# Moving the split of the up-projection weights to the Scalar engine, reordering the setup work on three engines, and regrouping the convolution matmuls so they start before the low parts are ready

A Trainium2 kernel in raw Bass, reviewed for correctness before it was run.

## The reference

~~~python
import numpy as np
import jax
import jax.numpy as jnp
def _softmax(x, axis=-1):
    return jax.nn.softmax(x, axis=axis)
def _gelu(x):
    return jax.nn.gelu(x, approximate=True)
def _silu(x):
    return jax.nn.silu(x)
def _sigmoid(x):
    return jax.nn.sigmoid(x)
def _layernorm(x, axis=-1, eps=1e-05):
    m = jnp.mean(x, axis=axis, keepdims=True)
    v = jnp.var(x, axis=axis, keepdims=True)
    return (x - m) / jnp.sqrt(v + eps)
def _scatter_add(tgt, idx, src, axis=0):
    return tgt.at[idx].add(src)
def _segment_sum(src, seg, n):
    return jax.ops.segment_sum(src, seg, n)
kernel_name = 'mk_adaln_ffn_d2_seqx_r8_4b042a'
def setup_inputs(seed: int=0):
    np.random.seed(seed)
    _w = jnp.asarray
    def _rec_inputs():
        import jax
        import jax.numpy as jnp
        _rk = jax.random.key(seed)
        x = 0.0001734 + 0.8201 * jax.random.normal(jax.random.fold_in(_rk, 1), (64, 32, 512), jnp.float32)
        _lenS = 32 - jax.random.randint(jax.random.fold_in(_rk, 7), (64,), 0, max(1, 32 // 4) + 1, jnp.int32)
        _lenS2 = 32 - jax.random.randint(jax.random.fold_in(_rk, 8), (64,), 0, max(1, 32 // 4) + 1, jnp.int32)
        itok_B_0_7 = jax.random.randint(jax.random.fold_in(_rk, 11), (64,), 0, 8, jnp.int32)
        itok_B_2182_4065 = jax.random.randint(jax.random.fold_in(_rk, 13), (64,), 2182, 4066, jnp.int32)
        itok_B_8_3872 = jax.random.randint(jax.random.fold_in(_rk, 14), (64,), 8, 3873, jnp.int32)
        return (x, itok_B_0_7, itok_B_2182_4065, itok_B_8_3872, _lenS)
    x, itok_B_0_7, itok_B_2182_4065, itok_B_8_3872, _lenS = _rec_inputs()
    def _L0_cond_setup():
        import jax, jax.numpy as jnp
        import numpy as np
        SESSION_CHANNELS = [128, 160, 192, 224, 240, 248, 252, 32]
        N_SESS = len(SESSION_CHANNELS)
        B, MAX_C, MAX_T = (16, 32, 512)
        HID, N_SRC = (64, 32)
        key = jax.random.key(seed)
        ks = jax.random.split(key, 7)
        session_ids = jax.random.randint(ks[0], (B,), 0, N_SESS)
        chan_table = jnp.asarray(SESSION_CHANNELS)
        channel_counts = chan_table[session_ids]
        seq_lens = jax.random.randint(ks[1], (B,), MAX_T // 2, MAX_T + 1)
        x = jax.random.normal(ks[2], (B, MAX_C, MAX_T), jnp.float32)
        cmask = (jnp.arange(MAX_C)[None, :] < channel_counts[:, None]).astype(x.dtype)
        tmask = (jnp.arange(MAX_T)[None, :] < seq_lens[:, None]).astype(x.dtype)
        x = x * cmask[:, :, None] * tmask[:, None, :]
        lim1 = 1.0 / np.sqrt(MAX_C)
        W_sess = jax.random.uniform(ks[3], (N_SESS, MAX_C, HID), jnp.float32, -lim1, lim1)
        b_sess = jax.random.uniform(ks[4], (N_SESS, HID), jnp.float32, -lim1, lim1)
        lim2 = 1.0 / np.sqrt(HID)
        W2 = jax.random.uniform(ks[5], (HID, N_SRC), jnp.float32, -lim2, lim2)
        b2 = jax.random.uniform(ks[6], (N_SRC,), jnp.float32, -lim2, lim2)
        return dict(x=x, session_ids=session_ids, channel_counts=channel_counts, seq_lens=seq_lens, W_sess=W_sess, b_sess=b_sess, W2=W2, b2=b2)
    _L0_cond_all = _L0_cond_setup()
    _L0_cond_in = {k: v for k, v in _L0_cond_all.items() if k in ('W_sess', 'b_sess', 'W2', 'b2')}
    del _L0_cond_all
    def _L0_ffn_setup():
        import jax, jax.numpy as jnp
        import numpy as np
        NUM_EXPERTS = 8
        TOP_K = 2
        RANK = 16
        LORA_ALPHA = 32
        SCALING = LORA_ALPHA / RANK
        key = jax.random.key(seed)
        ks = jax.random.split(key, 6)
        B, S, D_IN, D_OUT = (4, 256, 512, 512)
        x = jax.random.normal(ks[0], (B, S, D_IN), dtype=jnp.float32)
        W_base = jax.random.normal(ks[1], (D_OUT, D_IN), dtype=jnp.float32) * 0.02
        b_base = jax.random.normal(ks[2], (D_OUT,), dtype=jnp.float32) * 0.02
        W_router = jax.random.normal(ks[3], (NUM_EXPERTS, D_IN), dtype=jnp.float32) * 0.02
        A = jax.random.normal(ks[4], (NUM_EXPERTS, RANK, D_IN), dtype=jnp.float32) * 0.02
        Bm = jax.random.normal(ks[5], (D_OUT, RANK), dtype=jnp.float32) * 0.02
        Bm = jnp.broadcast_to(Bm, (NUM_EXPERTS, D_OUT, RANK)) * jnp.arange(1, NUM_EXPERTS + 1, dtype=jnp.float32)[:, None, None] * 0.2
        return {'x': x, 'W_base': W_base, 'b_base': b_base, 'W_router': W_router, 'A': A, 'B': Bm}
    _L0_ffn_all = _L0_ffn_setup()
    _L0_ffn_in = {k: v for k, v in _L0_ffn_all.items() if k in ('W_base', 'b_base', 'W_router', 'A', 'B')}
    del _L0_ffn_all
    def _L1_cond_setup():
        import math
        import jax, jax.numpy as jnp
        import numpy as np
        H, N, B, L = (32, 64, 16, 512)
        DT_MIN, DT_MAX = (0.001, 0.1)
        def _get_kernel(log_dt, C, log_A_real, A_imag, length):
            Cc = C[..., 0] + 1j * C[..., 1]
            dt = jnp.exp(log_dt)
            A = -jnp.exp(log_A_real) + 1j * A_imag
            dtA = A * dt[:, None]
            P = dtA[:, :, None] * jnp.arange(length, dtype=jnp.float32)
            Cs = Cc * (jnp.exp(dtA) - 1.0) / A
            K = 2.0 * jnp.einsum('hn,hnl->hl', Cs, jnp.exp(P)).real
            return K
        key = jax.random.key(seed)
        ks = jax.random.split(key, 6)
        u = jax.random.normal(ks[0], (B, H, L), dtype=jnp.float32)
        length = jax.random.randint(ks[1], (B,), 0, L)
        log_dt = jax.random.uniform(ks[2], (H,), dtype=jnp.float32) * (math.log(DT_MAX) - math.log(DT_MIN)) + math.log(DT_MIN)
        C = jax.random.normal(ks[3], (H, N, 2), dtype=jnp.float32)
        log_A_real = jnp.log(0.5 * jnp.ones((H, N), dtype=jnp.float32))
        A_imag = math.pi * jnp.broadcast_to(jnp.arange(N, dtype=jnp.float32), (H, N))
        D = jax.random.normal(ks[4], (H,), dtype=jnp.float32)
        return {'u': u, 'length': length, 'log_dt': log_dt, 'C': C, 'log_A_real': log_A_real, 'A_imag': A_imag, 'D': D}
    _L1_cond_all = _L1_cond_setup()
    _L1_cond_in = {k: v for k, v in _L1_cond_all.items() if k in ('log_dt', 'C', 'log_A_real', 'A_imag', 'D')}
    del _L1_cond_all
    def _L1_ffn_setup():
        import jax, jax.numpy as jnp
        import numpy as np
        B, L, H, Dh, M = (4, 256, 16, 32, 128)
        D = H * Dh
        key = jax.random.key(seed)
        kx, ku, kd, kp = jax.random.split(key, 4)
        x = jax.random.normal(kx, (B, L, D), dtype=jnp.float32)
        up = jax.random.normal(ku, (H, Dh, M), dtype=jnp.float32)
        down = jax.random.normal(kd, (H, M, Dh), dtype=jnp.float32)
        perm = jax.random.permutation(kp, D)
        return {'x': x, 'up': up, 'down': down, 'perm': perm}
    _L1_ffn_all = _L1_ffn_setup()
    _L1_ffn_in = {k: v for k, v in _L1_ffn_all.items() if k in ('up', 'down', 'perm')}
    del _L1_ffn_all
    return {'x': x, 'itok_B_0_7': itok_B_0_7, 'itok_B_2182_4065': itok_B_2182_4065, 'itok_B_8_3872': itok_B_8_3872, '_lenS': _lenS, 'L0_cond_W_sess': _L0_cond_in['W_sess'], 'L0_cond_b_sess': _L0_cond_in['b_sess'], 'L0_cond_W2': _L0_cond_in['W2'], 'L0_cond_b2': _L0_cond_in['b2'], 'L0_ffn_W_base': _L0_ffn_in['W_base'], 'L0_ffn_b_base': _L0_ffn_in['b_base'], 'L0_ffn_W_router': _L0_ffn_in['W_router'], 'L0_ffn_A': _L0_ffn_in['A'], 'L0_ffn_B': _L0_ffn_in['B'], 'L1_cond_log_dt': _L1_cond_in['log_dt'], 'L1_cond_C': _L1_cond_in['C'], 'L1_cond_log_A_real': _L1_cond_in['log_A_real'], 'L1_cond_A_imag': _L1_cond_in['A_imag'], 'L1_cond_D': _L1_cond_in['D'], 'L1_ffn_up': _L1_ffn_in['up'], 'L1_ffn_down': _L1_ffn_in['down'], 'L1_ffn_perm': _L1_ffn_in['perm']}
def reference(x, itok_B_0_7, itok_B_2182_4065, itok_B_8_3872, _lenS, L0_cond_W_sess, L0_cond_b_sess, L0_cond_W2, L0_cond_b2, L0_ffn_W_base, L0_ffn_b_base, L0_ffn_W_router, L0_ffn_A, L0_ffn_B, L1_cond_log_dt, L1_cond_C, L1_cond_log_A_real, L1_cond_A_imag, L1_cond_D, L1_ffn_up, L1_ffn_down, L1_ffn_perm):
    import jax
    import jax.numpy as jnp
    def _L0_cond_ref(x, session_ids, channel_counts, seq_lens, W_sess, b_sess, W2, b2):
        import jax, jax.numpy as jnp
        import numpy as np
        SESSION_CHANNELS = [128, 160, 192, 224, 240, 248, 252, 32]
        N_SESS = len(SESSION_CHANNELS)
        B, MAX_C, MAX_T = (16, 32, 512)
        HID, N_SRC = (64, 32)
        cmask = (jnp.arange(x.shape[1])[None, :] < channel_counts[:, None]).astype(x.dtype)
        xm = x * cmask[:, :, None]
        W = W_sess[session_ids]
        b = b_sess[session_ids]
        h = jnp.einsum('bct,bch->bht', xm, W) + b[:, :, None]
        h = jax.nn.gelu(h, approximate=False)
        out = jnp.einsum('bht,hs->bst', h, W2) + b2[None, :, None]
        tmask = (jnp.arange(x.shape[2])[None, :] < seq_lens[:, None]).astype(x.dtype)
        return out * tmask[:, None, :]
    def _L0_ffn_ref(x, W_base, b_base, W_router, A, B):
        import jax, jax.numpy as jnp
        import numpy as np
        NUM_EXPERTS = 8
        TOP_K = 2
        RANK = 16
        LORA_ALPHA = 32
        SCALING = LORA_ALPHA / RANK
        bs, seq, d_in = x.shape
        T = bs * seq
        xf = x.reshape(T, d_in)
        base = xf @ W_base.T + b_base
        logits = xf @ W_router.T
        rw, sel = jax.lax.top_k(logits, TOP_K)
        rw = jax.nn.softmax(rw, axis=-1)
        onehot = jax.nn.one_hot(sel, NUM_EXPERTS, dtype=rw.dtype)
        w = jnp.einsum('tk,tke->te', rw, onehot)
        h = jnp.einsum('td,erd->ter', xf, A)
        lora = jnp.einsum('ter,te,eor->to', h, w, B) * SCALING
        return (base + lora).reshape(bs, seq, -1)
    def _L1_cond_ref(u, length, log_dt, C, log_A_real, A_imag, D):
        import math
        import jax, jax.numpy as jnp
        import numpy as np
        H, N, B, L = (32, 64, 16, 512)
        DT_MIN, DT_MAX = (0.001, 0.1)
        def _get_kernel(log_dt, C, log_A_real, A_imag, length):
            Cc = C[..., 0] + 1j * C[..., 1]
            dt = jnp.exp(log_dt)
            A = -jnp.exp(log_A_real) + 1j * A_imag
            dtA = A * dt[:, None]
            P = dtA[:, :, None] * jnp.arange(length, dtype=jnp.float32)
            Cs = Cc * (jnp.exp(dtA) - 1.0) / A
            K = 2.0 * jnp.einsum('hn,hnl->hl', Cs, jnp.exp(P)).real
            return K
        Bq, Hq, Lq = u.shape
        mask = (jnp.arange(Lq) < length[:, None]).astype(u.dtype)
        u_m = u * mask[:, None, :]
        kernel = _get_kernel(log_dt, C, log_A_real, A_imag, Lq)
        n = 2 * Lq
        k_f = jnp.fft.rfft(kernel, n=n)
        u_f = jnp.fft.rfft(u_m, n=n)
        y = jnp.fft.irfft(u_f * k_f, n=n)[..., :Lq]
        y = y + u_m * D[:, None]
        return y * mask[:, None, :]
    def _L1_ffn_ref(x, up, down, perm):
        import jax, jax.numpy as jnp
        import numpy as np
        B, L, H, Dh, M = (4, 256, 16, 32, 128)
        D = H * Dh
        b, l, Dm = x.shape
        h, d = (up.shape[0], up.shape[1])
        unperm = jnp.argsort(perm)
        t = x.reshape(b * l, Dm)
        t = t[:, perm]
        t = t.reshape(b * l, h, d)
        t = jnp.einsum('bhd,hdm->bhm', t, up)
        t = jax.nn.gelu(t, approximate=False)
        t = jnp.einsum('bhm,hmd->bhd', t, down)
        t = t.reshape(b * l, h * d)
        t = t[:, unperm]
        out = t.reshape(b, l, Dm)
        return out
    x = x + _L0_ffn_ref(_L0_cond_ref(x, itok_B_0_7, _lenS, itok_B_2182_4065, L0_cond_W_sess, L0_cond_b_sess, L0_cond_W2, L0_cond_b2), L0_ffn_W_base, L0_ffn_b_base, L0_ffn_W_router, L0_ffn_A, L0_ffn_B)
    x = x + _L1_ffn_ref(_L1_cond_ref(x, itok_B_8_3872, L1_cond_log_dt, L1_cond_C, L1_cond_log_A_real, L1_cond_A_imag, L1_cond_D), L1_ffn_up, L1_ffn_down, L1_ffn_perm)
    return x
_drawn_inputs = setup_inputs
def setup_inputs(seed=0):
    import zlib
    import numpy as np
    out = dict(_drawn_inputs(seed))
    spreads = {'L1_cond_log_A_real': (-0.6931471824645996, 0.2)}
    factors = {'L0_cond_b_sess': 2.978, 'L0_ffn_W_router': 6.667, 'L0_ffn_A': 4.08, 'L0_ffn_B': 4.627}
    for name, (base, spread) in spreads.items():
        noise = np.random.default_rng([zlib.crc32(name.encode()), seed]).standard_normal(out[name].shape)
        drawn = base * np.exp(spread * noise) if base else spread * noise
        out[name] = jnp.asarray(drawn.astype(out[name].dtype))
    for name, factor in factors.items():
        out[name] = (out[name] * factor).astype(out[name].dtype)
    return out
~~~

## The kernel before

This version passed the check below.

Parts that the change does not touch are left out, as marked.

~~~python
from contextlib import ExitStack
import concourse.bass as bass
from concourse import mybir
P = 128
ALU = mybir.AluOpType
ACT = mybir.ActivationFunctionType
F32 = mybir.dt.float32
F16 = mybir.dt.float16
BF16 = mybir.dt.bfloat16
I32 = mybir.dt.int32
AX_X = mybir.AxisListType.X
ROUND = 1.5 * 2.0 ** 23
LOG2E = 1.4426950408889634
LN2_HI, LN2_LO = 0.693359375, -2.12194440e-4
EXP_COEFFS = [1 / 5040, 1 / 720, 1 / 120, 1 / 24, 1 / 6, 1 / 2, 1.0]
TWO_PI_PARTS = (6.28125, 1.9340515136718750e-3, 1.2556660176e-6)
HALF_PI = 1.5707963267948966
PI_BELOW = 3.1415925
BIG = 3.0e38
def adaln_ffn_kernel(nc, x, x_steps, sess_id, sess_chan_by4, seq_len, conv_len, w_sess, b_sess, w2, b2, w_base_t, b_base_c,
                     low_router_t, lora_b_t, log_dt, c_ri, log_a_re, a_im, d_skip, up, down, perm_c, perm_h, out):
    B, C, T = x.shape
    NS, _, HID = w_sess.shape
    NE = low_router_t.shape[1] - P
    RANK = P // NE
    NST = a_im.shape[1]
    NH, DH, M = up.shape
    KC = T // P
    NT = B * C // T
    TOK = T
    BPG = P // C
    NG = B // BPG
    GPT = NG // NT
    BPT = B // NT
    PAIRS = BPT // 2
    LR = P + NE
    CPQ = C // 4
    NA = 2
    CPA = C // NA
    TOKA = CPA * B
    HQ = NH // 4
    KLEN = T + P
    NI, NJ = 16, 32
    NL = NJ + 2 * NI
    k_rev = nc.dram_tensor("k_rev", [C, 2, KLEN], F16, kind="Internal")
    y_rows = [nc.dram_tensor(f"y_rows{a}", [2 * T, TOKA], F16, kind="Internal") for a in range(NA)]
    out_rows = out.rearrange("a t g h b -> (a t) (g h b)")
    with ExitStack() as ctx:
        def sb(name, shape, dt=F32):
            return ctx.enter_context(nc.sbuf_tensor(name, shape, dt))
        def sem(name):
            return ctx.enter_context(nc.semaphore(name))
# ... lines 53 to 56 left out
        quad_int = sb("quad_int", [P, 1], I32)
        low_half = sb("low_half", [P, 1])
        quad_of_p = sb("quad_of_p", [P, 1])
        chan_of_p = sb("chan_of_p", [P, 1])
# ... lines 61 to 87 left out
        lmask = sb("lmask", [P, KC, B])
        wb_hi = sb("wb_hi", [P, KC, T], F16)
        wb_lo = sb("wb_lo", [P, KC, T], BF16)
        ar_hi = sb("ar_hi", [P, KC, LR], F16)
        ar_lo = sb("ar_lo", [P, KC, LR], BF16)
        b_hi = sb("b_hi", [P, T], F16)
        b_lo = sb("b_lo", [P, T], BF16)
        bb_col = sb("bb_col", [P, KC])
        up_st = sb("up_st", [P, NH, M], F16)
        down_sb = sb("down_sb", [P, NH, DH])
        perm_sb = sb("perm_sb", [P, KC], I32)
# ... lines 99 to 115 left out
        u = sb("u", [P, 2, KC, C, BPT])
        u_hi = sb("u_hi", [P, KC, C, B], F16)
        u_lo = sb("u_lo", [P, KC, C, B], BF16)
        toep_0 = sb("toep_0", [P, 8, 2, T], F16)
        spare = toep_0[:, :, :, :].rearrange("p n two t -> p (n two t)").bitcast(F32)
        wb_t = spare[:, 0:KC * T].rearrange("p (k t) -> p k t", k=KC)
        up_t = spare[:, KC * T:KC * T + NH * M].rearrange("p (h m) -> p h m", h=NH)
        spare = u_lo[:, :, :, :].rearrange("p k c b -> p (k c b)").bitcast(F32)
        ar_t = spare[:, 0:KC * LR].rearrange("p (k n) -> p k n", k=KC)
        b_t = spare[:, KC * LR:KC * LR + T]
        kz = sb("kz", [C, NST + 1])
        kc = sb("kc", [C, NST, 2])
# ... lines 128 to 150 left out
        zeros = sb("zeros", [C, 2, P], F16)
        def toep(h, part):
            if h < C // 4:
                t = toep_0[:, h]
# ... lines 155 to 157 left out
            else:
                t = x_sb[:, h - C // 2, :].bitcast(F16).rearrange("p (two l) -> p two l", two=2)
            return t if part is None else t[:, part, :] if part == 0 else t[:, part, :].bitcast(BF16)
        y32 = w_raw[:, :, :].rearrange("p n h -> p (n h)").rearrange("p (n c k b) -> p n c k b", n=2, c=2, k=KC)
        def y_part(quarter, part):
            if quarter % 2 == 1:
                return c0_lo[:, part].bitcast(F16)
            t = w_bd[:, :, :, :].rearrange("p n b h -> p (n b h)").bitcast(F16)
            return t.rearrange("p (two k n) -> p two k n", two=2, k=KC)[:, part]
        def y_pair(n, part):
            j = n % (CPQ // 2)
            return y_part(n // (CPQ // 2), part)[:, :, 2 * B * j:2 * B * (j + 1)].rearrange("p k (c b) -> p c k b", c=2)
        def stacked(a, h):
            if a == 0:
                return toep(h, None).rearrange("p two l -> p (two l)")
            t = (w_bd[:, :, :, :].rearrange("p n b h -> p (n b h)"), None, tables[:, 0:2048], tables[:, 2048:4096])[h // 4]
            if h // 4 == 1:
                t = (wb_hi, wb_lo)[h % 4 // 2].rearrange("p k t -> p (k t)").bitcast(F16)
                return t[:, TOKA * (h % 2):TOKA * (h % 2 + 1)]
            return t.bitcast(F16)[:, TOKA * (h % 4):TOKA * (h % 4 + 1)]
        hid1 = hid0
        ot = u[:, :, :, :, :].rearrange("p a k h b -> p (a k h b)").rearrange("p (n t) -> p n t", t=TOKA)
        bank = [ctx.enter_context(nc.psum_tensor(f"bank{i}", [P, 512], F32)) for i in range(8)]
# ... lines 181 to 193 left out
        s_x = [sem(f"s_x{i}") for i in range(NG)]
        s_wb = sem("s_wb")
        s_ar = sem("s_ar")
        s_bb = sem("s_bb")
        s_kin = sem("s_kin")
        s_l1 = sem("s_l1")
        s_upd = sem("s_upd")
        s_dbc = sem("s_dbc")
        s_cst = sem("s_cst")
        s_idn = sem("s_idn")
        s_z0 = sem("s_z0")
        s_row = sem("s_row")
# ... lines 206 to 214 left out
        s_cl = sem("s_cl")
        s_wh = sem("s_wh")
        s_wl = sem("s_wl")
        s_up = sem("s_up")
        s_ul = sem("s_ul")
        s_fd = [sem(f"s_fd{i}") for i in range(2)]
        s_ff = [sem(f"s_ff{i}") for i in range(2)]
# ... lines 222 to 235 left out
        s_xt = [sem(f"s_xt{g}") for g in range(NT)]
        s_uf = sem("s_uf")
        s_yh = sem("s_yh")
        s_cd = sem("s_cd")
# ... lines 240 to 273 left out
        sess_even_odd = sess_id.rearrange("(one b) -> one b", one=1)
        regions = ((slice(0, NJ), offs[:, 2:3], offs[:, 3:4]), (slice(NJ, NJ + NI), -PI_BELOW, PI_BELOW),
                   (slice(NJ + NI, NL), -PI_BELOW - HALF_PI, PI_BELOW - HALF_PI))
        re, im = k4[:, 0, 0, :], k4[:, 1, 0, :]
        em1, ex, exm2 = ks[:, 6, 0:NST], ks[:, 7, 0:NST], ks[:, 3, 0:NST]
# ... lines 279 to 283 left out
        def _(sp):
# ... lines 285 to 295 left out
            for i in range(GPT, 2 * GPT):
                sp.dma_start(x_sb[:, i, :], xg[i]).then_inc(s_x[i], 16)
            sp.dma_start(wb_t, w_base_t.rearrange("(k p) o -> p k o", p=P)).then_inc(s_wb, 16)
            sp.dma_start(b_t, lora_b_t).then_inc(s_wb, 16)
            sp.dma_start(bb_col[:, :], b_base_c).then_inc(s_bb, 16)
            sp.dma_start(clen_sb[:, :], conv_len.rearrange("(one b) -> one b", one=1).broadcast_to([P, B])).then_inc(s_clen, 16)
# ... lines 302 to 305 left out
            def load_steps(g):
                if g >= 2:
                    sp.wait_ge(s_res[g - 2], 32)
                    sp.wait_ge(s_ul, KC * (g - 1))
                sp.dma_start(u[:, g % 2].rearrange("p k h b -> p k (h b)"),
                             x_steps[g].rearrange("(k p) h b -> p k (h b)", p=P)).then_inc(s_xt[g], 16)
# ... lines 312 to 322 left out
                sp.dma_start(x_sb[:, i, :], xg[i]).then_inc(s_x[i], 16)
            for r in range(4):
                sp.dma_start(up_t[DH * r:DH * (r + 1)], up.rearrange("h d m -> d h m")).then_inc(s_upd, 16)
            sp.dma_start(down_sb[:, :, :], down.rearrange("h m d -> m h d")).then_inc(s_l1, 16)
            store_result(0)
            load_steps(2)
            store_result(1)
            load_steps(3)
            sp.dma_start(k_rev[:, :, T:KLEN], zeros[:, :, :]).then_inc(s_kr, 16)
            sp.wait_ge(s_ks, 1)
            for part in range(2):
                sp.dma_start(k_rev[:, part, 0:T].rearrange("h (i j) -> i h j", j=NJ), k_half[:, :, part, :]).then_inc(s_kr, 16)
            sp.wait_ge(s_kr, 48)
            def load_toeplitz(g):
                for h in range(CPQ * g, CPQ * (g + 1)):
                    src = bass.AP(tensor=k_rev, offset=2 * h * KLEN, ap=[[1, P], [KLEN, 2], [1, T]])
                    sp.dma_start(toep(h, None), src).then_inc(s_tp[h // 4], 16)
            def store_rows(g):
                sp.wait_ge(s_ye, (g + 1) * CPQ // 2)
                for part in range(2):
                    sp.dma_start(y_rows[g // 2][T * part:T * (part + 1), TOK * (g % 2):TOK * (g % 2 + 1)].rearrange(
                        "(k p) n -> p k n", p=P), y_part(g, part)).then_inc(s_ys[g], 16)
            sp.wait_ge(s_wbl, 1)
            sp.wait_ge(s_up, 3)
            load_toeplitz(0)
            load_toeplitz(1)
            store_result(2)
            sp.wait_ge(s_hd, 2 * NG)
            load_toeplitz(2)
            load_toeplitz(3)
            store_result(3)
            for g in range(4):
                store_rows(g)
        @block.gpsimd
        def _(pool):
            nc.gpsimd.memset(w2_bd[:, :], 0.0)
            nc.gpsimd.memset(zeros[:, :, :], 0.0).then_inc(s_z0, 1)
            nc.gpsimd.memset(ones[:, :], 1.0)
            for i, v in enumerate((0.25, HALF_PI, 0.0)):
                nc.gpsimd.memset(halves[:, i:i + 1], v)
            nc.gpsimd.iota(p_int[:, :], [[0, 1]], base=0, channel_multiplier=1)
            nc.gpsimd.iota(p_col[:, :], [[0, 1]], base=0, channel_multiplier=1, allow_small_or_imprecise_dtypes=True)
            nc.gpsimd.iota(step_of[:, :], [[P, KC]], base=0, channel_multiplier=1, allow_small_or_imprecise_dtypes=True)
            nc.gpsimd.iota(rstep_of[:, :], [[P, KC]], base=P - 1, channel_multiplier=-1, allow_small_or_imprecise_dtypes=True)
            nc.gpsimd.iota(quad_iota[:, :], [[1, BPG]], base=0, channel_multiplier=0, allow_small_or_imprecise_dtypes=True)
            nc.gpsimd.iota(ramp[:, :], [[-1, NE]], base=NE, channel_multiplier=0, allow_small_or_imprecise_dtypes=True)
            nc.gpsimd.iota(lgrid[:, 0:NJ], [[-1, NJ]], base=NJ - 1, channel_multiplier=0, allow_small_or_imprecise_dtypes=True)
            nc.gpsimd.iota(lgrid[:, NJ:NL], [[0, 2], [-NJ, NI]], base=T - NJ, channel_multiplier=0,
                           allow_small_or_imprecise_dtypes=True).then_inc(s_cst, 1)
            nc.gpsimd.memset(ident[:, :], 0.0).then_inc(s_idn, 1)
            pool.wait_ge(s_idn, 1)
            nc.gpsimd.affine_select(out=ident[:, :], in_=ident[:, :], compare_op=ALU.not_equal, fill=1.0, base=0,
                                    pattern=[[-1, P]], channel_multiplier=1).then_inc(s_idn, 1)
            nc.gpsimd.memset(low_half[:, :], 1.0).then_inc(s_idn, 1)
            pool.wait_ge(s_idn, 3)
            nc.gpsimd.affine_select(out=low_half[:, :], in_=low_half[:, :], compare_op=ALU.is_ge, fill=0.0, base=-P // 2,
                                    pattern=[[0, 1]], channel_multiplier=1).then_inc(s_idn, 1)
            pool.wait_ge(s_row, 1)
            def session_weights(i):
                nc.gpsimd.indirect_dma_start(
                    out=w_raw[:, i, :], out_offset=None, in_=w_sess.rearrange("e c h -> (e c) h"),
                    in_offset=bass.IndirectOffsetOnAxis(ap=row_w[:, i:i + 1], axis=0)).then_inc(s_wg[i], 16)
            for i in range(NG):
                session_weights(i)
            def stack_up():
                pool.wait_ge(s_upd, 64)
                pool.wait_ge(s_idn, 4)
                nc.gpsimd.tensor_copy(up_st[:, :, :], up_t).then_inc(s_up, 1)
                pool.wait_ge(s_up, 1)
                nc.gpsimd.tensor_scalar(up_st[:, :, :], up_st[:, :, :], low_half[:, 0:1], None, ALU.mult).then_inc(s_up, 1)
                pool.wait_ge(s_up, 2)
                nc.gpsimd.tensor_tensor(up_st[:, :, :], up_t, up_st[:, :, :], ALU.subtract).then_inc(s_up, 1)
            pool_chain = [0]
            def then(ins):
                pool_chain[0] += 1
                ins.then_inc(s_pch, 1)
                pool.wait_ge(s_pch, pool_chain[0])
            def kernel_gain():
                G = nc.gpsimd
                pool.wait_ge(s_kb, 1)
                pool.wait_ge(s_ke, 1)
                cr, ci = kc[:, :, 0], kc[:, :, 1]
                then(G.tensor_tensor(ei, ex, ksin[:, 0, :], ALU.mult))
                then(G.tensor_tensor(er, ksin[:, 1, :], ksin[:, 1, :], ALU.mult))
                then(G.tensor_tensor(er, er, exm2, ALU.mult))
                then(G.tensor_tensor(er, er, em1, ALU.add))
                then(G.tensor_tensor(nr, cr, er, ALU.mult))
                then(G.tensor_tensor(t1, ci, ei, ALU.mult))
                then(G.tensor_tensor(nr, nr, t1, ALU.subtract))
                then(G.tensor_tensor(ni, cr, ei, ALU.mult))
                then(G.tensor_tensor(t1, ci, er, ALU.mult))
                then(G.tensor_tensor(ni, ni, t1, ALU.add))
                then(G.tensor_tensor(t1, nr, ar, ALU.mult))
                then(G.tensor_tensor(er, ni, ai, ALU.mult))
                then(G.tensor_tensor(t1, t1, er, ALU.add))
                then(G.tensor_tensor(ei, nr, ai, ALU.mult))
                then(G.tensor_tensor(er, ni, ar, ALU.mult))
                then(G.tensor_tensor(ei, ei, er, ALU.subtract))
                then(G.tensor_tensor(k4[:, 2, 0, :], t1, inv, ALU.mult))
                then(G.tensor_tensor(k4[:, 2, 1, :], ei, inv, ALU.mult))
                G.tensor_copy(k4[:, 3, 0, :], k4[:, 2, 1, :])
                G.tensor_scalar(k4[:, 3, 1, :], k4[:, 2, 0, :], -1.0, None, ALU.mult).then_inc(s_k4, 1)
            def cond_lo(n):
                g, i = n // GPT, n % GPT
                pool.wait_ge(s_ch, n + 1)
                nc.gpsimd.tensor_tensor(c0_lo[:, g % 2, :, P * i:P * (i + 1)], c0[:, n % 4, :].rearrange("p (k n) -> p k n", k=KC),
                                        c0_hi[:, g % 2, :, P * i:P * (i + 1)], ALU.subtract).then_inc(s_cl, 1)
            def result_lo(g, i):
                pool.wait_ge(s_uf, KC * g + i + 1)
                b = slice(BPT * g, BPT * (g + 1))
                nc.gpsimd.tensor_tensor(u_lo[:, i, :, b], u[:, g % 2, i], u_hi[:, i, :, b], ALU.subtract).then_inc(s_ul, 1)
            for g in range(NT):
                for i in range(GPT):
                    cond_lo(GPT * g + i)
                if g == 0:
                    kernel_gain()
                    pool.wait_ge(s_wh, 2)
                    nc.gpsimd.tensor_tensor(wb_lo[:, :, :], wb_t, wb_hi[:, :, :], ALU.subtract).then_inc(s_wbl, 1)
                if g == 1:
                    pool.wait_ge(s_kf, 1)
                    nc.gpsimd.tensor_tensor(decay, k4t[:, 0, :].unsqueeze(2).broadcast_to([P, C, NJ + NI]),
                                            lgrid[:, 0:NJ + NI].unsqueeze(1).broadcast_to([P, C, NJ + NI]), ALU.mult).then_inc(s_kd0, 1)
                if g >= 1:
                    for i in range(KC):
                        result_lo(g - 1, i)
                if g == 2:
                    stack_up()
            for i in range(KC):
                result_lo(NT - 1, i)
            pool.wait_ge(s_yrow, 1)
            for a in range(NA):
                for q in range(2):
                    pool.wait_ge(s_ys[2 * a + q], 32)
                for j in range(NH // 2):
                    nc.gpsimd.indirect_dma_start(
                        out=stacked(a, 2 * j), out_offset=None, in_=y_rows[a][:, :],
                        in_offset=bass.IndirectOffsetOnAxis(ap=yrow_sb[:, j:j + 1], axis=0)).then_inc(s_yg[NH // 2 * a + j], 16)
            for g in range(NT):
                pool.wait_ge(s_res[g], 32)
            for n in range(NA * HQ):
                pool.wait_ge(s_oe, 2 * (n + 1))
                nc.gpsimd.indirect_dma_start(
                    out=out_rows, out_offset=bass.IndirectOffsetOnAxis(ap=orow_sb[:, n // HQ, n % HQ:n % HQ + 1], axis=0),
                    in_=ot[:, n % 4, :], in_offset=None, compute_op=ALU.add).then_inc(s_add[n % 4], 16)
            for i in range(4):
                pool.wait_ge(s_add[i], 16 * NA * HQ // 4)
        @block.scalar
        def _(act):
            act.dma_start(sid_e[:, :], sess_even_odd.broadcast_to([NS, B])).then_inc(s_bs, 16)
            act.dma_start(bs_sb[:, :], b_sess).then_inc(s_bs, 16)
            act.dma_start(b2_row[:, :], b2.rearrange("(one s) -> one s", one=1).broadcast_to([P, C])).then_inc(s_b2, 16)
            act.wait_ge(s_z0, 1)
            for i in range(2):
                act.dma_start(w2_bd[HID * i:HID * (i + 1), C * i:C * (i + 1)], w2).then_inc(s_w2, 16)
            def gelus(g):
                for j in range(PAIRS):
                    n = PAIRS * g + j
                    act.wait_ge(s_hd, n + 1)
                    if n >= 4:
                        act.wait_ge(s_hu, n // 2 - 1)
                    nc.scalar.activation(hid0[:, n % 4, :], ps_h[n % 4][:, :], ACT.Gelu,
                                         bias=bias_h[:, n:n + 1]).then_inc(s_hg, 1)
            act.wait_ge(s_ff[unit["bias"] % 2], 1)
            def cond_hi(n):
                g, i = n // GPT, n % GPT
                act.wait_ge(s_cv, n + 1)
                if g >= 2 and i == 0:
                    wait_filled(act, f"oc{g - 2}{KC - 1}")
                nc.scalar.copy(c0_hi[:, g % 2, :, P * i:P * (i + 1)],
                               c0[:, n % 4, :].rearrange("p (k n) -> p k n", k=KC)).then_inc(s_ch, 1)
            gelus(0)
            act.wait_ge(s_ar, 16)
            nc.scalar.copy(ar_hi[:, :, :], ar_t).then_inc(s_wh, 1)
            for n in range(GPT):
                cond_hi(n)
            act.wait_ge(s_ka, 1)
            nc.scalar.activation(ksin[:, 0, :], ks[:, 5, 0:NST], ACT.Sin)
            nc.scalar.activation(ksin[:, 1, :], ks[:, 5, 0:NST], ACT.Sin, scale=0.5).then_inc(s_kb, 1)
            act.wait_ge(s_wb, 32)
            nc.scalar.copy(wb_hi[:, :, :], wb_t).then_inc(s_wh, 1)
            nc.scalar.copy(b_hi[:, :], b_t).then_inc(s_wh, 1)
            for g in range(NT):
                if g + 1 < NT:
                    gelus(g + 1)
                    for n in range(GPT * (g + 1), GPT * (g + 2)):
                        cond_hi(n)
                wait_filled(act, f"hw{g}")
                if g >= 1:
                    wait_filled(act, f"oc{g - 1}{KC - 1}")
                nc.scalar.copy(hwt_hi[:, :], ring(f"hw{g}")[:, :]).then_inc(s_hwt, 1)
                if g == 0:
                    act.wait_ge(s_kf, 1)
                    for cols, bias in ((slice(0, NJ), offs[:, 0:1]), (slice(NJ, NJ + NI), halves[:, 2:3]),
                                       (slice(NJ + NI, NL), halves[:, 0:1])):
                        last = nc.scalar.activation(turns[:, :, cols], ph[:, :, cols], ACT.Identity, bias=bias, scale=1.0 / (4 * HALF_PI))
                    last.then_inc(s_kt0, 1)
                if g == 1:
                    act.wait_ge(s_ka, 2)
                    act.wait_ge(s_kd0, 1)
                    for cols, bias in ((slice(0, NJ), offs[:, 1:2]), (slice(NJ, NJ + NI), halves[:, 2:3]),
                                       (slice(NJ + NI, NL), halves[:, 1:2])):
                        nc.scalar.activation(turns[:, :, cols], ph[:, :, cols], ACT.Sin, bias=bias)
                    nc.scalar.activation(decay, decay, ACT.Exp).then_inc(s_kb, 1)
                for i in range(KC):
                    wait_freed(act, f"oc{g}{i}")
                    nc.scalar.copy(u_hi[:, i, :, BPT * g:BPT * (g + 1)], u[:, g % 2, i]).then_inc(s_uf, 1)
            for n in range(C // 2):
                quarter, j = n // (CPQ // 2), n % (CPQ // 2)
                if quarter >= 2 and j == 0:
                    act.wait_ge(s_ys[quarter - 2], 32)
                act.wait_ge(s_yf, n + 1)
                nc.scalar.copy(y_pair(n, 0), y32[:, n % 2]).then_inc(s_yh, 1)
            for n in range(4 * NH):
                act.wait_ge(s_ud, n + 1)
                if n >= 8:
                    act.wait_ge(s_od, n // 4 - 1)
                nc.scalar.activation(hid1[:, n % 8, :], ps_u[n % 6][:, :], ACT.Gelu).then_inc(s_ug, 1)
        @block.vector
        def _(dve):
            V = nc.vector
            chain = [0]
            def link(ins):
                chain[0] += 1
                ins.then_inc(s_dch, 1)
                dve.wait_ge(s_dch, chain[0])
            dve.wait_ge(s_cst, 1)
            link(V.tensor_scalar(chan_int[:, :], p_int[:, :], C - 1, None, ALU.bitwise_and))
# ... lines 550 to 574 left out
            def kernel_phases():
# ... lines 576 to 583 left out
                src = im
                for part in TWO_PI_PARTS:
                    link(V.scalar_tensor_tensor(ks[:, 5, 0:NST], ks[:, 4, 0:NST], -part, src, ALU.mult, ALU.add))
                    src = ks[:, 5, 0:NST]
                V.tensor_scalar(ks[:, 5, 0:NST], src, -PI_BELOW, PI_BELOW, ALU.max, ALU.min).then_inc(s_ka, 1)
            def kernel_exp():
                link(V.tensor_scalar(kz[:, 0:NST], re, -87.0, None, ALU.max))
                exp_small(ks[:, 2, 0:NST], ksc[:, 0:NST], kz[:, 0:NST], ks[:, 0, 0:NST], ks[:, 1, 0:NST])
                scale = ksc[:, 0:NST].bitcast(F32)
                link(V.tensor_scalar(ks[:, 3, 0:NST], scale, 1.0, None, ALU.subtract))
                link(V.tensor_tensor(em1, ks[:, 2, 0:NST], scale, ALU.mult))
                link(V.tensor_tensor(em1, em1, ks[:, 3, 0:NST], ALU.add))
                link(V.tensor_scalar(ex, em1, 1.0, None, ALU.add))
# ... lines 597 to 697 left out
            def kernel_out():
# ... lines 699 to 701 left out
                HALF = C // 2
# ... lines 703 to 708 left out
                V.tensor_tensor(k_half[:, :, 1, :].bitcast(BF16), k_sb, k_half[:, :, 0, :], ALU.subtract).then_inc(s_ks, 1)
            def result(g, i):
                if i == 0:
                    dve.wait_ge(s_xt[g], 16)
# ... lines 713 to 748 left out
            for n in range(GPT):
                cond_out(n)
            dve.wait_ge(s_wh, 1)
            V.tensor_tensor(ar_lo[:, :, :], ar_t, ar_hi[:, :, :], ALU.subtract).then_inc(s_wl, 1)
            for n in range(GPT, 2 * GPT):
# ... lines 754 to 759 left out
            for g in range(NT - 1):
                route_top(g)
                cond_out(GPT * (g + 1))
                route_exp(g)
                cond_out(GPT * (g + 1) + 1)
                route_weights(g)
                cond_out(GPT * (g + 1) + 2)
                cond_out(GPT * (g + 1) + 3)
                if g == 0:
                    dve.wait_ge(s_wh, 3)
                    V.tensor_tensor(b_lo[:, :], b_t, b_hi[:, :], ALU.subtract).then_inc(s_wl, 1)
                turned_lo(g)
                if g == 0:
                    kernel_tables()
                if g + 2 < NT:
                    for n in range(GPT * (g + 2), GPT * (g + 3)):
                        weights(n)
                if g == 0:
                    result(g, 0)
                    kernel_turns()
                    result(g, 1)
                    kernel_reduced(0)
                    result(g, 2)
                    kernel_reduced(1)
                    kernel_reduced(2)
                    result(g, 3)
                    kernel_bounds()
                if g == 1:
                    result(g, 0)
                    set_rows()
                    result(g, 1)
                    result(g, 2)
                    kernel_factors()
                    result(g, 3)
            route_top(NT - 1)
            kernel_out()
            result(NT - 2, 0)
            route_exp(NT - 1)
            result(NT - 2, 1)
            route_weights(NT - 1)
            result(NT - 2, 2)
            result(NT - 2, 3)
            turned_lo(NT - 1)
            for i in range(KC):
                result(NT - 1, i)
            def conv_out(n):
                dve.wait_ge(s_cd, 2 * (n + 1))
                if n >= 2:
                    dve.wait_ge(s_ye, n - 1)
                V.tensor_tensor(y32[:, n % 2], ps_y[n % 2][:, :].rearrange("p (c k b) -> p c k b", c=2, k=KC),
                                lmask[:, :, :].unsqueeze(1).broadcast_to([P, 2, KC, B]), ALU.mult).then_inc(s_yf, 1)
            def conv_lo(n):
                dve.wait_ge(s_yh, n + 1)
                V.tensor_tensor(y_pair(n, 1), y32[:, n % 2], y_pair(n, 0), ALU.subtract).then_inc(s_ye, 1)
            def both_halves(m):
                a, q = m // HQ, m % HQ
                for j in range(2 * q, 2 * q + 2):
# ... lines 817 to 822 left out
            def heads_out(n):
                dve.wait_ge(s_od, n + 1)
                m = n // 2
                if m >= 4 and n % 2 == 0:
                    dve.wait_ge(s_add[m % 4], 16 * (m // 4))
                v = ot[:, m % 4, :].rearrange("p (g h b) -> p h g b", g=NT, h=CPA)[:, CPQ * (n % 2):CPQ * (n % 2 + 1)]
# ... lines 829 to 840 left out
            for n in range(2 * NA * HQ):
                heads_out(n)
                if n % 2 == 1 and n // 2 + 3 < NA * HQ:
                    both_halves(n // 2 + 3)
        @block.tensor
        def _(pe):
# ... lines 847 to 855 left out
            def cond(g):
                cond_first(GPT * g)
                for n in range(GPT * g, GPT * (g + 1)):
# ... lines 859 to 868 left out
                    for i in range(2):
                        for k in range(KC):
                            o = P * k + 2 * C * i
                            last = mm(ps_c[n % 2][:, o:o + 2 * C], hid0[:, (2 * n + i) % 4, P * k:P * (k + 1)], w2_bd[:, :],
                                      start=False, stop=(i == 1 and k == KC - 1), skip_group_check=True)
                    last.then_inc(s_hu, 1)
            pe.wait_ge(s_ohe, 1)
# ... lines 876 to 878 left out
            cond(0)
            pe.wait_ge(s_idn, 2)
            pe.wait_ge(s_wl, 1)
            def low_rank(g):
                for i in range(2):
# ... lines 884 to 889 left out
                    for s in range(2):
                        pe.wait_ge(s_cl, GPT * g + 2 * i + s + 1)
                        tok = slice(P * (2 * i + s), P * (2 * i + s + 1))
                        for k in range(KC):
                            for c, w in ((c0_hi, ar_hi), (c0_hi, ar_lo), (c0_lo, ar_hi)):
                                last = mm(acc[:, LR * s:LR * (s + 1)], c[:, g % 2, k, tok], w[:, k, :],
                                          start=(k == 0 and c is c0_hi and w is ar_hi), stop=(k == KC - 1 and c is c0_lo))
                    if g == NT - 1:
                        last.then_inc(s_lr3, 1)
# ... lines 899 to 910 left out
            def linear(g, i):
                acc = ring(f"oc{g}{i}")
                wait_free(pe, f"oc{g}{i}")
                out_steps = slice(P * i, P * (i + 1))
                for k in range(KC):
                    for w, c in ((wb_hi, c0_hi), (wb_hi, c0_lo), (wb_lo, c0_hi)):
                        mm(acc[:, :], w[:, k, out_steps], c[:, g % 2, k, :],
                           start=(k == 0 and w is wb_hi and c is c0_hi), stop=False, skip_group_check=True)
                if i == 0:
                    pe.wait_ge(s_ff[unit[f"hw{g}"] % 2], unit[f"hw{g}"] // 2 + 1)
                for w, h in ((b_hi, hwt_hi), (b_hi, hwt_lo), (b_lo, hwt_hi)):
                    last = mm(acc[:, :], w[:, out_steps], h[:, :], start=False, stop=(w is b_lo), skip_group_check=True)
                filled(last, f"oc{g}{i}")
            for g in range(NT - 1):
# ... lines 925 to 935 left out
                    pe.wait_ge(s_wbl, 1)
                    pe.wait_ge(s_wl, 2)
                if g == NT - 2:
                    low_rank(NT - 1)
                    pe.wait_ge(s_kt, 1)
                    pe.wait_ge(s_cv, NG)
                    for i in range(2):
                        for h in range(C // 2):
                            hh = C // 2 * i + h
                            last = mm(ps_c[i][0:NI, NJ * h:NJ * (h + 1)], coarse[:, hh, :], fine[:, hh, :], start=True, stop=True)
                        last.then_inc(s_kd, 1)
                linear(g, 0)
                linear(g, 1)
                linear(g, 2)
                linear(g, 3)
            low_rank_turned(NT - 1)
            for i in range(KC):
                linear(NT - 1, i)
            def conv(h):
                pe.wait_ge(s_tp[h // 4], 64)
                if h % 2 == 0 and h >= 4:
                    pe.wait_ge(s_yf, h // 2 - 1)
                acc = ps_y[(h // 2) % 2][:, KC * B * (h % 2):KC * B * (h % 2 + 1)]
                for d in range(KC):
                    block_d = slice(P * (KC - 1 - d), P * (KC - d))
                    for part, v in ((0, u_hi), (0, u_lo), (1, u_hi)):
                        last = mm(acc[:, B * d:KC * B], toep(h, part)[:, block_d], v[:, 0:KC - d, h, :],
                                  start=(d == 0 and part == 0 and v is u_hi), stop=(d == KC - 1 and part == 1),
                                  skip_group_check=True)
                last.then_inc(s_cd, 1)
            def rise(n):
                a, h, half = n // (2 * NH), n % (2 * NH) // 8 * 4 + n % 4, n % 8 // 4
                if n % 8 == 0:
                    pe.wait_ge(s_st, NH // 2 * a + h // 2 + 2)
                if n == 4:
                    pe.wait_ge(s_yf, C // 2)
                if n >= 6:
                    pe.wait_ge(s_ug, n - 5)
                mm(ps_u[n % 6][:, :], up_st[:, h, :], stacked(a, h)[:, TOK * half:TOK * (half + 1)],
                   start=True, stop=True).then_inc(s_ud, 1)
            def falls(n):
                q = n % (2 * HQ) // 2
                pe.wait_ge(s_ug, 4 * (n + 1))
                if n >= 2:
                    pe.wait_ge(s_oe, n - 1)
                for i in range(4):
                    last = mm(ps_o[n % 2][DH * i:DH * (i + 1), :], down_sb[:, 4 * q + i, :], hid1[:, (4 * n + i) % 8, :],
                              start=True, stop=True)
                last.then_inc(s_od, 1)
            pe.wait_ge(s_ul, NT * KC)
            for h in range(C):
                conv(h)
            pe.wait_ge(s_l1, 96)
            pe.wait_ge(s_up, 3)
            for n in range(4):
                rise(n)
            for n in range(NH):
                for i in range(4):
                    if 4 * (n + 1) + i < 4 * NH:
                        rise(4 * (n + 1) + i)
                falls(n)
def kernel(**inputs):
    import numpy as _np
    import concourse.bacc as _bacc
    from concourse import mybir as _mybir
    from concourse.bass_utils import run_bass_kernel_spmd as _run
    v = {name: _np.asarray(a) for name, a in inputs.items()}
    low = v["L0_ffn_A"].reshape(-1, v["L0_ffn_A"].shape[2])
    laid_out = {
        "x": v["x"],
        "x_steps": v["x"].reshape(4, -1, *v["x"].shape[1:]).transpose(0, 3, 2, 1),
        "sess_id": v["itok_B_0_7"],
        "sess_chan_by4": _np.concatenate([v["itok_B_0_7"].reshape(-1, 4).T, v["_lenS"].reshape(-1, 4).T], axis=1),
        "seq_len": v["itok_B_2182_4065"],
        "conv_len": v["itok_B_8_3872"],
        "w_sess": v["L0_cond_W_sess"],
        "b_sess": v["L0_cond_b_sess"],
# ... lines 1013 to 1030 left out
    for name, a in laid_out.items():
        a = _np.ascontiguousarray(a)
        arrays[f"in_{name}"] = a
        args.append(nc.dram_tensor(f"in_{name}", a.shape, _mybir.dt.from_np(a.dtype), kind="ExternalInput").ap())
    batches, channels, steps = v["x"].shape
    res = nc.dram_tensor("out_dram", (2, steps, 4, channels // 2, batches // 4), _mybir.dt.float32, kind="ExternalOutput").ap()
# ... lines 1037 to 1040 left out
~~~

## The change

The change shortens the path into the convolution and takes work off GpSimd. The masked high half of the up weights becomes one ScalarE activation with a per-partition scale, leaving GpSimd a single subtraction. The base-weight split moves ahead of the kernel-gain arithmetic on ScalarE and GpSimd, and VectorE finishes the fourth result block before the remaining kernel-table steps. Each convolution channel now runs both products with `u_hi` first and the `u_lo` product last, so TensorE waits only for `s_uf` at the start and for `s_ul` inside channel 0.

~~~diff
--- before.py
+++ after.py
@@ -342,9 +342,9 @@
                 for part in range(2):
                     sp.dma_start(y_rows[g // 2][T * part:T * (part + 1), TOK * (g % 2):TOK * (g % 2 + 1)].rearrange(
                         "(k p) n -> p k n", p=P), y_part(g, part)).then_inc(s_ys[g], 16)
             sp.wait_ge(s_wbl, 1)
-            sp.wait_ge(s_up, 3)
+            sp.wait_ge(s_up, 2)
             load_toeplitz(0)
             load_toeplitz(1)
             store_result(2)
             sp.wait_ge(s_hd, 2 * NG)
@@ -384,14 +384,9 @@
                     in_offset=bass.IndirectOffsetOnAxis(ap=row_w[:, i:i + 1], axis=0)).then_inc(s_wg[i], 16)
             for i in range(NG):
                 session_weights(i)
             def stack_up():
-                pool.wait_ge(s_upd, 64)
-                pool.wait_ge(s_idn, 4)
-                nc.gpsimd.tensor_copy(up_st[:, :, :], up_t).then_inc(s_up, 1)
                 pool.wait_ge(s_up, 1)
-                nc.gpsimd.tensor_scalar(up_st[:, :, :], up_st[:, :, :], low_half[:, 0:1], None, ALU.mult).then_inc(s_up, 1)
-                pool.wait_ge(s_up, 2)
                 nc.gpsimd.tensor_tensor(up_st[:, :, :], up_t, up_st[:, :, :], ALU.subtract).then_inc(s_up, 1)
             pool_chain = [0]
             def then(ins):
                 pool_chain[0] += 1
@@ -434,11 +429,11 @@
             for g in range(NT):
                 for i in range(GPT):
                     cond_lo(GPT * g + i)
                 if g == 0:
-                    kernel_gain()
                     pool.wait_ge(s_wh, 2)
                     nc.gpsimd.tensor_tensor(wb_lo[:, :, :], wb_t, wb_hi[:, :, :], ALU.subtract).then_inc(s_wbl, 1)
+                    kernel_gain()
                 if g == 1:
                     pool.wait_ge(s_kf, 1)
                     nc.gpsimd.tensor_tensor(decay, k4t[:, 0, :].unsqueeze(2).broadcast_to([P, C, NJ + NI]),
                                             lgrid[:, 0:NJ + NI].unsqueeze(1).broadcast_to([P, C, NJ + NI]), ALU.mult).then_inc(s_kd0, 1)
@@ -494,14 +489,14 @@
             act.wait_ge(s_ar, 16)
             nc.scalar.copy(ar_hi[:, :, :], ar_t).then_inc(s_wh, 1)
             for n in range(GPT):
                 cond_hi(n)
+            act.wait_ge(s_wb, 32)
+            nc.scalar.copy(wb_hi[:, :, :], wb_t).then_inc(s_wh, 1)
+            nc.scalar.copy(b_hi[:, :], b_t).then_inc(s_wh, 1)
             act.wait_ge(s_ka, 1)
             nc.scalar.activation(ksin[:, 0, :], ks[:, 5, 0:NST], ACT.Sin)
             nc.scalar.activation(ksin[:, 1, :], ks[:, 5, 0:NST], ACT.Sin, scale=0.5).then_inc(s_kb, 1)
-            act.wait_ge(s_wb, 32)
-            nc.scalar.copy(wb_hi[:, :, :], wb_t).then_inc(s_wh, 1)
-            nc.scalar.copy(b_hi[:, :], b_t).then_inc(s_wh, 1)
             for g in range(NT):
                 if g + 1 < NT:
                     gelus(g + 1)
                     for n in range(GPT * (g + 1), GPT * (g + 2)):
@@ -522,8 +517,11 @@
                     for cols, bias in ((slice(0, NJ), offs[:, 1:2]), (slice(NJ, NJ + NI), halves[:, 2:3]),
                                        (slice(NJ + NI, NL), halves[:, 1:2])):
                         nc.scalar.activation(turns[:, :, cols], ph[:, :, cols], ACT.Sin, bias=bias)
                     nc.scalar.activation(decay, decay, ACT.Exp).then_inc(s_kb, 1)
+                    act.wait_ge(s_upd, 64)
+                    act.wait_ge(s_idn, 4)
+                    nc.scalar.activation(up_st[:, :, :], up_t, ACT.Identity, scale=low_half[:, 0:1]).then_inc(s_up, 1)
                 for i in range(KC):
                     wait_freed(act, f"oc{g}{i}")
                     nc.scalar.copy(u_hi[:, i, :, BPT * g:BPT * (g + 1)], u[:, g % 2, i]).then_inc(s_uf, 1)
             for n in range(C // 2):
@@ -780,18 +778,18 @@
                     result(g, 1)
                     kernel_reduced(0)
                     result(g, 2)
                     kernel_reduced(1)
+                    result(g, 3)
                     kernel_reduced(2)
-                    result(g, 3)
                     kernel_bounds()
                 if g == 1:
                     result(g, 0)
                     set_rows()
                     result(g, 1)
                     result(g, 2)
+                    result(g, 3)
                     kernel_factors()
-                    result(g, 3)
             route_top(NT - 1)
             kernel_out()
             result(NT - 2, 0)
             route_exp(NT - 1)
@@ -955,13 +953,15 @@
                 pe.wait_ge(s_tp[h // 4], 64)
                 if h % 2 == 0 and h >= 4:
                     pe.wait_ge(s_yf, h // 2 - 1)
                 acc = ps_y[(h // 2) % 2][:, KC * B * (h % 2):KC * B * (h % 2 + 1)]
-                for d in range(KC):
-                    block_d = slice(P * (KC - 1 - d), P * (KC - d))
-                    for part, v in ((0, u_hi), (0, u_lo), (1, u_hi)):
+                for part, v in ((0, u_hi), (1, u_hi), (0, u_lo)):
+                    if h == 0 and v is u_lo:
+                        pe.wait_ge(s_ul, NT * KC)
+                    for d in range(KC):
+                        block_d = slice(P * (KC - 1 - d), P * (KC - d))
                         last = mm(acc[:, B * d:KC * B], toep(h, part)[:, block_d], v[:, 0:KC - d, h, :],
-                                  start=(d == 0 and part == 0 and v is u_hi), stop=(d == KC - 1 and part == 1),
+                                  start=(d == 0 and part == 0 and v is u_hi), stop=(d == KC - 1 and v is u_lo),
                                   skip_group_check=True)
                 last.then_inc(s_cd, 1)
             def rise(n):
                 a, h, half = n // (2 * NH), n % (2 * NH) // 8 * 4 + n % 4, n % 8 // 4
@@ -981,13 +981,13 @@
                 for i in range(4):
                     last = mm(ps_o[n % 2][DH * i:DH * (i + 1), :], down_sb[:, 4 * q + i, :], hid1[:, (4 * n + i) % 8, :],
                               start=True, stop=True)
                 last.then_inc(s_od, 1)
-            pe.wait_ge(s_ul, NT * KC)
+            pe.wait_ge(s_uf, NT * KC)
             for h in range(C):
                 conv(h)
             pe.wait_ge(s_l1, 96)
-            pe.wait_ge(s_up, 3)
+            pe.wait_ge(s_up, 2)
             for n in range(4):
                 rise(n)
             for n in range(NH):
                 for i in range(4):
~~~

## The check

The check is the build for the chip, then a run in the instruction-level simulator with its race detector on. The run must end, and the outputs must be finite and agree with the reference within bounds. The ways it can end:

A. it passes
B. a data race: two accesses to the same memory (SBUF, PSUM or DRAM) that nothing orders, a PSUM bank conflict among them
C. a semaphore race: a wait that different increments can meet, or an increment or clear that is not ordered with a wait and can change what the wait sees
D. deadlock or hang: instructions wait on each other for ever, whether the build finds the cycle, the simulator stops, or the run times out
E. NaN or inf turns up in an output or on the way
F. wrong values: finite, but they differ from the reference by more than the check allows
G. a read of memory that was never written or still holds another tile's data, or an access out of bounds
H. the build refuses the kernel: no space, an operand or instruction that the hardware rules do not allow, or a check of the builder such as low-precision accumulation
I. the chip stops the program with an error

## The review, before the run

**`up_st`, `up_t`, `s_up`.** ScalarE waits `s_upd` 64 (four loads of 16) and `s_idn` 4 (the last `affine_select` on `low_half`). It then writes `up_st` and increments to 1. GpSimd waits 1, subtracts in place and increments to 2. Only ScalarE can satisfy the wait for 1, because GpSimd's own increment follows it.

SP and PE now wait for 2, which equals the total. GpSimd reads `up_t` without its own `s_upd` wait, but the order passes through ScalarE, as it already does for `wb_t` behind `s_wh`. `load_toeplitz(0)` overwrites `up_t` only after `s_up` 2, which covers both readers.

**Values of the split.** `low_half` is 0 for p < 64 and 1 above. ScalarE computes func(scale·in + bias) in fp32, so `Identity` gives 0 or the fp16 rounding of `up_t`. The subtraction then leaves the high part below and the remainder above, as before. The scale is an fp32 `[P, 1]` operand, and shapes match at `[P, NH, M]`.

**New ScalarE wait at g == 1.** SP issues the `up_t` loads before `store_result(0)`. The visible code before them is plain loads, and `load_steps` waits only for g >= 2. Nothing visible there needs ScalarE to have passed g == 1. The part of SP just above is not shown.

**`wb_lo` before `kernel_gain`.** `s_wh` still counts `ar_hi`, `wb_hi`, `b_hi` as 1, 2, 3, all on ScalarE. `s_wh` no longer implies that the Sin ran, and `s_wbl` no longer implies the gain. `kernel_gain` waits `s_kb` and `s_ke` itself and publishes `s_k4`. `wb_hi` needs only `s_wb` 32, from two loads. No cycle appears.

**`ar_t` and `b_t` inside `u_lo`.** `result_lo(0, 0)` overwrites them after `s_uf` 1. That follows `result(0, 0)` on VectorE, which comes after `b_lo`. This is unchanged.

**VectorE reordering.** `result(0,3)` needs `linear(0,3)`, and `result(1,3)` needs `linear(1,3)`. PE runs both before its `s_kt` wait at g == NT - 2 = 2. `result` calls keep their mutual order, so ring counts hold. `kernel_factors` can no longer delay `u_hi` of step 1.

The least certain place is `kernel_reduced(2)` now directly before `kernel_bounds`. The Trainium skill's VectorE page says the drain does not make a same-engine read-after-write safe, so a link is needed, and both bodies are hidden. The old code ran `kernel_reduced(1)` directly before `kernel_reduced(2)`. If these successively reduce one array, as the three `TWO_PI_PARTS` suggest, that adjacency already needed a link. The intervening `result` was not an evident substitute for one.

**Convolution PSUM.** The first matmul (d = 0, part 0, `u_hi`) starts and covers all 256 columns. The other eleven accumulate, and the last (`u_lo`, d = 3) stops. The Trainium skill's PSUM page says a start clears written bits across the bank. The odd channel starts only after its even neighbour has finished, so the even sums survive. The same twelve products are summed, and only the fp32 order differs.

**Earlier PE start.** `s_uf` 16 means every `u_hi` copy is done, hence `result(3,3)` and earlier VectorE PSUM reads. The old `s_ul` 16 added only GpSimd work, and GpSimd has no PSUM access. Between `s_uf` 16 and `s_ul` 16, VectorE is held at `s_cd` and ScalarE at `s_yf`, so nobody else touches the `ps_y` banks.

`s_ul` reaches 4 × 4 = 16 and is awaited before the first `u_lo` read. The first `s_cd` increment comes after that wait, so `y32` and the reuse of `u` as `ot` remain ordered behind `result_lo`.

**Other checks.** `s_tp` waits, `s_yf` reuse and `stacked` gathers are untouched. No new uninitialised read or overflow appears.

Chances: A 88%, B 5%, C 1%, D 2%, E 0.5%, F 1.5%, G 0.5%, H 1%, I 0.5%.

Forecast: A

## The result

The version passed the check.

## Which parts matter

Each of these was run through the same check:

- the change without its part at lines 388 to 441 (from `pool.wait_ge(s_upd, 64)`) of the kernel before: failed with a data race ("RaceCondition: Single-core race (core 0) / READ(up_st) without proper synchronization with prior op WRITE(up_st) which is Pool instruction #82, but this READ is only synchronized with Pool instructions through #69. / Prior Instruction I-325 :  PL TensorCopy wait:S[s_idn]>=4 out=[dt.float16@up_st_set:[[2048, 128], [1, 2048]]] in=[dt.float32@toep_0_set+2048:[[4096, 128], [1, 2048]]]  update:S[s_up]++1")
- the change without its part at lines 498 to 503 (from `act.wait_ge(s_ka, 1)`) of the kernel before: passed the check
- the change without its part at lines 792 to 963 (from `kernel_factors()`) of the kernel before: read memory that it had not written, or went out of bounds ("RuntimeError: Attempt to read data for sbuf tensor u_lo (id: 70) accessed memory that's partially uninitialized")

## Why

**`up_st` and `s_up`.** In the new code ScalarE waits for `s_upd` 64 and `s_idn` 4, writes `up_st` through `ACT.Identity`, and brings `s_up` to 1. GpSimd waits for 1, subtracts in place, and brings it to 2. SP and PE wait for 2, which is the total. Each value has one possible producer.

The first run with a part left out tests this. With the GpSimd part reverted, the old `tensor_copy` and `tensor_scalar` come back beside ScalarE's write, so `s_up` receives four increments from two engines. A wait for 1 or 2 can then be met without the write it should cover. The detector reported an unordered `READ(up_st)` against the GpSimd `TensorCopy`. The printed text does not name the reader. GpSimd's own `tensor_scalar` fits, since ScalarE's increment can meet its wait for 1; PE's `rise` fits less well, since it follows the wait for all 16 `s_ul` increments, the last of which come after the copy in GpSimd's order.

Leaving the consumers' `wait_ge(s_up, 3)` in place would have stopped SP and PE for good, since only two increments exist (not run).

**`u_lo` behind a later wait.** PE now enters the convolution on `pe.wait_ge(s_uf, NT * KC)`, which is 16 `u_hi` copies and says nothing about the last `result_lo` writes. The new loop runs both `u_hi` products first. Before the first `u_lo` matmul of channel 0 it executes `pe.wait_ge(s_ul, NT * KC)`. PE works in program order, so one wait serves all 32 channels.

The third run decides this. It keeps the `s_uf` entry wait but restores the old loop, where `u_lo` is the second operand and no `s_ul` wait stands. The simulator refused a read of `u_lo` as "partially uninitialized".

The partial state fits the layout. `ar_t` and `b_t` occupy 4·136 + 512 = 1056 of the 4096 fp32 words that `u_lo` spans, and in the code shown only `result_lo` fills the rest. The run reverted the `result(g, 3)` move at g == 1 as well, but the message names `u_lo`, so the missing wait is the likely cause.

**PSUM accumulation.** The start flag stays on the first matmul (part 0, `u_hi`, d = 0), which covers all 256 columns of the channel. The other eleven products follow, and stop moved with the new last group, `v is u_lo`. The odd channel starts in the same bank only after its even neighbour's last matmul, so no open sum is cut. The passing run agrees; no run varied the flags alone.

**Later reuse.** `ot` overlays `u`, which GpSimd reads in `result_lo`. The first `s_cd` increment follows the `s_ul` wait, so VectorE's first convolution output, and everything after it, still comes after the last `result_lo`.

**`wb_lo` before `kernel_gain`.** `s_wbl` no longer implies that the gain is done. SP also waits for `s_up` 2 before the Toeplitz loads. That increment comes from `stack_up` at g == 2, after `kernel_gain` in GpSimd's order. PE's use of `s_wbl` concerns `wb_lo`.

**ScalarE order.** The second run, without the earlier `wb_hi` and `b_hi` copies, passed. That part is therefore not needed for correctness, and both orders pass the check.

**What is not settled.** No run isolates `kernel_reduced(2)` directly before `kernel_bounds`, or the two `result` moves. Those bodies are left out above, so only the two passing runs, which both contain them, speak for them.

## On a chip

The upper half of `up_st` subtracts an fp16 value rounded by ScalarE's `Identity`, while the lower half is rounded by GpSimd, so the pair sums to the weight, up to the rounding of the remainder, only if both engines round alike. The Trainium skill's ScalarE page gives `identity` a generation budget of 1 ULP, which is small, and nothing shown compares the two roundings on a chip. No timing gain is shown either.

## The review in hindsight

The forecast was right. Two steps decided it, and the runs bear out both. The first is "Only ScalarE can satisfy the wait for 1, because GpSimd's own increment follows it": the run in which either engine could meet the wait for 1 raced. The second is that `s_ul` "is awaited before the first `u_lo` read": the run without that wait read unwritten bytes.

One point was passed over. Under "Values of the split" the review says the subtraction "leaves the high part below and the remainder above, as before". Before the change, one engine rounded both the stored high part and the one subtracted; now GpSimd rounds the first and ScalarE the second. The check passed, so in the simulator any difference stayed within the bounds.

The review called `kernel_reduced(2)` next to `kernel_bounds` its least certain place. No race appeared there, and the bodies are left out above.

## What to carry to other kernels

When a step moves to another engine, recount every increment of its semaphore and check that each wait value can be reached only through the increments it is meant to cover; a leftover increment on the old engine can let a wait pass before the write it should cover. When an entry wait is weakened so that work can start early, find the first read or overwrite of each buffer the old wait covered and check that a wait for that buffer stands before it. Reordering the loop and moving the wait belong together: here the weaker entry wait with the old loop read unwritten memory.
